# A change to a kernel

A Trainium2 kernel in Tile for eight cores. Each change is traced through the code before it is run; then its result is given, and at the end why.

## The inputs

From the reference program:

~~~python
kernel_name = 'mk_macaron_d1_jaxref_r8_d86179'
~~~

The reference program's inputs, by name, type and shape, before any split over the cores:

~~~text
L0_attn_x: bfloat16 [2, 1024, 128]
L0_attn_W_kv_down: bfloat16 [128, 128]
L0_attn_W_k_up: bfloat16 [128, 128]
L0_attn_W_v_up: bfloat16 [128, 128]
L0_attn_W_q: bfloat16 [128, 128]
L0_attn_W_q_rope: bfloat16 [128, 32]
L0_attn_W_k_rope: bfloat16 [128, 32]
L0_attn_W_o: bfloat16 [128, 128]
L0_ffn_gate_weight: bfloat16 [32, 128]
L0_ffn_gate_up_proj: bfloat16 [32, 192, 128]
L0_ffn_down_proj: bfloat16 [32, 128, 96]
~~~

## The kernel

This version passes the check below. Parts that the changes do not touch are left out, as marked.

~~~python
import numpy as np
import ml_dtypes
import concourse.bass as bass
from concourse import mybir
BF = mybir.dt.bfloat16
F = mybir.dt.float32
I32 = mybir.dt.int32
H = mybir.dt.float16
ACT = mybir.ActivationFunctionType
OP = mybir.AluOpType
AX = mybir.AxisListType
GROUPS = [list(range(8))]
P = 128
SCALE = 1.0 / float(np.sqrt(40.0))
BIG = -30000.0
SAFE = 60.0
# ... lines 17 to 20 left out
def _tables():
# ... lines 22 to 24 left out
    pcf = np.zeros((8, P, 264), np.float32)
    pcb = np.zeros((8, P, P), np.float32)
    il = np.arange(16)
    for c in range(8):
        t = 8 * np.arange(P) + c
        pcf[c, :, 0:128] = 1.0
        for base in (32, 96):
            for half in (0, 16):
                pcf[c, base + half:base + half + 16, 0:128] = cos[t].T
                pcf[c, base + half:base + half + 16, 128:256] = sin[t].T
        pcf[c, :, 256:264] = (np.arange(8) < c).astype(np.float32)[None, :]
# ... lines 36 to 50 left out
    cb[:, 148:276] = np.repeat(cb[:, 128:132], 32, axis=1)
    bf = ml_dtypes.bfloat16
    return pcf, pcb.astype(bf), cb.astype(bf)
class S:
    pass
def ln(nc, wk, x, xn, epst, mhalf):
    st = wk.tile([P, 6], F, name="ln_st")
    mv = wk.tile([P, 2], F, name="ln_mv")
    rs = wk.tile([P, 1], F, name="ln_rs")
    nc.vector.bn_stats(out=st[:], in_=x)
    nc.vector.bn_aggr(out=mv[:], in_=st[:])
    nc.gpsimd.tensor_scalar(out=rs[:], in0=mv[:, 1:2], scalar1=EPS, scalar2=None, op0=OP.add)
    nc.gpsimd.tensor_tensor(out=rs[:], in0=rs[:], in1=mhalf, op=OP.pow)
    nc.vector.tensor_scalar(out=xn, in0=x, scalar1=mv[:, 0:1], scalar2=rs[:], op0=OP.subtract, op1=OP.mult)
def load(tc, s, ins, cp):
    nc = tc.nc
    pcf_h, pcb_h, cb_h = [nc.inline_tensor(a, name=n) for a, n in zip(_tables(), ("t_pcf", "t_pcb", "t_cb"))]
    s.xb = cp.tile([P, 2, P], BF, name="xb")
    s.cb = cp.tile([P, 276], BF, name="cb")
    s.pcf = cp.tile([P, 264], F, name="pcf")
# ... lines 71 to 74 left out
    s.wd = cp.tile([P, P], BF, name="wd")
    s.up = cp.tile([P, 288], BF, name="up")
    s.wq = cp.tile([P, P], BF, name="wq")
    s.wqr = cp.tile([P, 32], BF, name="wqr")
    s.wop = cp.tile([P, 4, P], BF, name="wop")
    gu = ins["L0_ffn_gate_up_proj"]
    for g, eng in enumerate((nc.scalar, nc.sync)):
        eng.dma_start(out=s.wg[:, g, :, :], in_=gu[:, g * 96:(g + 1) * 96, :].rearrange("e (kj s) d -> e kj s d", s=3))
    pid = nc.sync.partition_id()
    nc.sync.dma_start(out=s.xb[:], in_=ins["L0_attn_x"].rearrange("b (i c) d -> i b c d", c=8)[:, :, bass.ds(pid, 1), :])
    s.warm = cp.tile([P, 1], F, name="warm")
    s.cf = cp.tile([P, P], F, name="cf")
    nc.vector.memset(s.warm[:], 0.0)
    nc.scalar.activation(out=s.warm[:], in_=s.warm[:], func=ACT.Silu)
# ... lines 89 to 100 stand in the diff
    nc.gpsimd.memset(s.mhalf[:], -0.5)
    nc.gpsimd.memset(s.cf[:], 1.0)
    nc.gpsimd.affine_select(out=s.cf[:], in_=s.cf[:], pattern=[[-1, P]], base=0, channel_multiplier=1, compare_op=OP.is_equal, fill=0.0)
    s.idt = cp.tile([P, P], BF, name="idt")
    nc.vector.tensor_copy(out=s.idt[:], in_=s.cf[:])
    s.one = cp.tile([P, P], BF, name="one")
    nc.vector.memset(s.one[:], 1.0)
    nc.vector.memset(s.wop[:].rearrange("p a b -> p (a b)").bitcast(F), 0.0)
    s.idb = s.idt[:]
    s.onesb = s.one[:]
    s.ub = s.cb[:, 0:128]
    s.mq = s.cb[:, 128:132]
    s.mrhs = s.cb[:, 132:148]
    s.mqx = s.cb[:, 148:276]
def load_late(tc, ins, s):
    wo = ins["L0_attn_W_o"].rearrange("(g h r) d -> h r g d", h=4, r=8)
    for h in range(4):
        tc.nc.sync.dma_start(out=s.wop[h * 32:h * 32 + 8, :, :], in_=wo[h])
def bcast(tc, dst, src, pat, view=None, stream=None):
    with tc.collective(replica_groups=GROUPS, shared_outs=[dst], sems=1, stream=stream) as cc:
        (recv,) = cc.sems
        n = cc.remote_dma_broadcast_einops(dst if view is None else view, src, remote_sem=recv, repeat=pat)
        cc.wait_inc(recv, n, acquire=[dst])
def route_local(nc, s, wk, ps, xnt32, mask, em, rec):
    pl = ps.tile([P, 32], F, tag="misc", name="pl")
# ... lines 126 to 133 left out
    nc.vector.tensor_tensor(out=mask, in0=rep[:], in1=lg[:], op=OP.not_equal)
# ... lines 135 to 137 left out
    nc.vector.tensor_scalar(out=nm[:], in0=m8[:, 0:1], scalar1=-0.5, scalar2=None, op0=OP.mult)
    nc.scalar.activation(out=th[:], in_=lg[:], func=ACT.Tanh, scale=0.5, bias=nm[:])
    nc.vector.tensor_scalar(out=td[:], in0=th[:], scalar1=-1.0, scalar2=1.0, op0=OP.mult, op1=OP.add)
    nc.vector.reciprocal(out=td[:], in_=td[:])
    nc.vector.scalar_tensor_tensor(out=td[:], in0=th[:], scalar=1.0, in1=td[:], op0=OP.add, op1=OP.mult)
    nc.vector.scalar_tensor_tensor(out=em, in0=td[:], scalar=1.0, in1=mask, op0=OP.mult, op1=OP.mult, accum_out=sm[:])
    nc.vector.reciprocal(out=rec, in_=sm[:])
    nc.vector.tensor_scalar(out=rec, in0=rec, scalar1=0.5, scalar2=None, op0=OP.mult)
def route_global(nc, s, wk, ps, mall, b, em, wexp):
    pp = ps.tile([P, 32], F, tag="misc", name="pp")
    seq = [(s.lm[:, r, :], mall(r, b)) for r in range(8)]
    if b:
        seq += [(s.onesb, mall(r, 0)) for r in range(8)]
    for k, (a, m) in enumerate(seq):
        nc.tensor.matmul(pp[:], lhsT=a, rhs=m, start=(k == 0), stop=(k == len(seq) - 1))
    wkx = wk.tile([P, 32, 4], H, name="wkx")
    nc.vector.scalar_tensor_tensor(out=wkx[:], in0=pp[:, :, None].to_broadcast([P, 32, 4]), scalar=127.5, in1=em[:, :, None].to_broadcast([P, 32, 4]), op0=OP.is_lt, op1=OP.mult)
    pe = ps.tile([P, P], F, tag="misc", name="pe")
    nc.tensor.matmul(pe[:], lhsT=wkx[:].rearrange("p e k -> p (e k)"), rhs=s.idb, start=True, stop=True)
    nc.scalar.copy(out=wexp, in_=pe[:])
def chunk_w(s, gu, j):
    return s.wt[:].rearrange("p r f -> p (r f)")[:, bass.ds(gu * 24 + j, P, step=48)]
def general(tc, s, outs):
    nc = tc.nc
    with tc.sbuf_pool(name="g_c", bufs=1) as gp, tc.sbuf_pool(name="g_w", bufs=2) as wk, tc.psum_pool(name="g_ps", bufs=2) as ps:
        xt = gp.tile([P, 2, P], F, name="g_x")
        nc.vector.tensor_copy(out=xt[:], in_=s.xb[:])
        def lnt(b, xnt, xnt32=None):
            xn = wk.tile([P, P], F, name="g_xn")
            ln(nc, wk, xt[:, b, :], xn[:], None, s.mhalf[:])
            pt = ps.tile([P, P], F, tag="misc", name="g_pt")
            nc.tensor.transpose(pt[:], xn[:], s.cf[:])
            nc.scalar.copy(out=xnt, in_=pt[:])
            if xnt32 is not None:
                nc.vector.tensor_copy(out=xnt32, in_=pt[:])
        def moe():
            mask = gp.tile([P, 2, 32], BF, name="g_mask")
            mall = gp.tile([P, 8, 2, 32], BF, name="g_mall")
            em = gp.tile([P, 2, 32], F, name="g_em")
            rec = gp.tile([P, 2], F, name="g_rec")
            xnt = gp.tile([P, 2, P], H, name="g_xnt")
            for b in range(2):
                x32 = wk.tile([P, P], F, name="g_x32")
                lnt(b, xnt[:, b, :], x32[:])
                route_local(nc, s, wk, ps, x32[:], mask[:, b, :], em[:, b, :], rec[:, b:b + 1])
            bcast(tc, mall[:], mask[:], "R p b e -> S p R b e")
            for b in range(2):
                wexp = wk.tile([P, P], H, name="g_wexp")
                route_global(nc, s, wk, ps, lambda r, bb: mall[:, r, bb, :], b, em[:, b, :], wexp[:])
                hw = wk.tile([P, 24, P], BF, name="g_hw")
                for j in range(24):
                    pgu = ps.tile([P, 2, P], F, tag="misc", name="g_pgu")
# ... lines 190 to 195 left out
                    nc.vector.tensor_mul(hw[:, j, :], h[:], wexp[:])
                po = ps.tile([P, P], F, tag="misc", name="g_po")
                for j in range(24):
                    nc.tensor.matmul(po[:], lhsT=hw[:, j, :], rhs=chunk_d(s, j), start=(j == 0), stop=(j == 23))
                nc.vector.scalar_tensor_tensor(out=xt[:, b, :], in0=po[:], scalar=rec[:, b:b + 1], in1=xt[:, b, :], op0=OP.mult, op1=OP.add)
        def attn():
# ... lines 202 to 204 left out
            nc.vector.reduce_sum(out=cv[:], in_=s.pcf[:, 256:264], axis=AX.X)
            nc.vector.tensor_scalar(out=iv[:], in0=iv[:], scalar1=cv[:], scalar2=-3.0e37, op0=OP.is_gt, op1=OP.mult)
            kl = gp.tile([P, 2, 2, P], H, name="g_kl")
            ql = gp.tile([P, 2, 2, P], H, name="g_ql")
            vl = gp.tile([P, 2, P], H, name="g_vl")
            ka = gp.tile([P, 8, 2, 2, P], H, name="g_ka")
            va = gp.tile([P, 8, 2, P], H, name="g_va")
            for b in range(2):
                xnt = wk.tile([P, P], H, name="g_xa")
                lnt(b, xnt[:])
                for base, dst in ((0, kl), (3, ql)):
                    pk = ps.tile([P, 3, P], F, tag="misc", name="g_pk")
                    for a in range(3):
                        nc.tensor.matmul(pk[:, a, :], lhsT=s.wkq[:, base + a, :], rhs=xnt[:], start=(a == 0), stop=(a == 2), skip_group_check=True)
                    ms = wk.tile([P, P], F, name="g_ms")
                    nk = wk.tile([P, 2, P], F, name="g_nk")
                    nc.vector.tensor_mul(ms[:], pk[:, 2, :], s.pcf[:, 128:256])
                    nc.vector.tensor_mul(nk[:], pk[:, 0:2, :], s.pcf[:, None, 0:128].to_broadcast([P, 2, P]))
                    nc.vector.tensor_add(dst[:, b], nk[:], ms[:, None, :].to_broadcast([P, 2, P]))
                pv = ps.tile([P, P], F, tag="misc", name="g_pv")
                nc.tensor.matmul(pv[:], lhsT=xnt[:], rhs=s.wv[:], start=True, stop=True)
                nc.scalar.copy(out=vl[:, b, :], in_=pv[:])
            bcast(tc, ka[:].rearrange("p r b a t -> p r (b a t)"), kl[:].rearrange("p b a t -> p (b a t)"), "R p f -> S p R f")
            bcast(tc, va[:].rearrange("p r b t -> p r (b t)"), vl[:].rearrange("p b t -> p (b t)"), "R p f -> S p R f")
            for b in range(2):
                at = wk.tile([P, 16, 32], BF, name="g_at")
                nc.vector.memset(at[:], 0.0)
                for h in range(16):
                    g, h4 = h // 4, h % 4
                    a, r0 = g // 2, (g % 2) * 64
                    qh = wk.tile([P, P], H, name="g_qh")
                    nc.vector.tensor_mul(qh[r0:r0 + 64], ql[r0:r0 + 64, b, a, :], s.mq[r0:r0 + 64, h4:h4 + 1].to_broadcast([64, P]))
                    sc = wk.tile([P, 8, P], F, name="g_sc")
                    for c4 in range(2):
                        pq = ps.tile([P, 4, P], F, tag="misc", name="g_pq")
                        nc.tensor.matmul(pq[:], lhsT=qh[r0:r0 + 64], rhs=ka[r0:r0 + 64, c4 * 4:c4 * 4 + 4, b, a, :], start=True, stop=True)
                        nc.vector.tensor_add(sc[:, c4 * 4:c4 * 4 + 4, :], pq[:], iv[:, c4 * 4:c4 * 4 + 4, :])
                    mx = wk.tile([P, 1], F, name="g_mx")
                    nc.vector.tensor_reduce(out=mx[:], in_=sc[:], axis=AX.XY, op=OP.max)
                    nc.vector.tensor_scalar(out=mx[:], in0=mx[:], scalar1=-1.0, scalar2=None, op0=OP.mult)
# ... lines 245 to 247 left out
                    pw = ps.tile([P, 8, P], BF, tag="misc", name="g_pw")
                    for c in range(8):
                        nc.tensor.transpose(pw[:, c, :], w[:, c, :], s.idb)
                    wt = wk.tile([P, 8, P], BF, name="g_wt")
                    nc.vector.tensor_copy(out=wt[:], in_=pw[:])
                    po = ps.tile([P, 8], F, tag="misc", name="g_pav")
# ... lines 254 to 256 left out
                    nc.vector.tensor_scalar(out=at[:, h, 0:8], in0=po[:], scalar1=sm[:], scalar2=None, op0=OP.mult)
                pa = ps.tile([P, 4, P], BF, tag="misc", name="g_pa")
                for g in range(4):
                    nc.tensor.transpose(pa[:, g, :], at[:, 4 * g:4 * g + 4, :].rearrange("p a b -> p (a b)"), s.idb)
                att = wk.tile([P, 4, P], BF, name="g_att")
                nc.vector.tensor_copy(out=att[:], in_=pa[:])
                po2 = ps.tile([P, P], F, tag="misc", name="g_po2")
# ... lines 264 to 269 left out
        for b in range(2):
            fb = wk.tile([P, P], BF, name="g_fb")
            fa = gp.tile([P, 8, P], BF, name=f"g_fa{b}")
            nc.vector.tensor_copy(out=fb[:], in_=xt[:, b, :])
            bcast(tc, fa[:], fb[:], "R p d -> S p R d")
            nc.sync.dma_start(out=outs[0][b].rearrange("(i c) d -> i c d", c=8), in_=fa[:])
def route_local(nc, s, wk, ps, xnt32, mask, em, rec):
    fin = route_mask(nc, s, wk, ps, xnt32, mask)
    fin(em, rec)
def route_mask(nc, s, wk, ps, xnt32, mask):
    pl = ps.tile([P, 32], F, tag="misc", name="pl")
    nc.tensor.matmul(pl[:], lhsT=xnt32, rhs=s.gt[:], start=True, stop=True)
    m8 = wk.tile([P, 8], F, name="m8")
    lg = wk.tile([P, 32], F, name="lg")
    rep = wk.tile([P, 32], F, name="rep")
    nc.vector.max(out=m8[:], in_=pl[:])
    nc.vector.tensor_copy(out=lg[:], in_=pl[:])
    nc.vector.match_replace(out=rep[:], in_to_replace=m8[:], in_values=lg[:], imm_value=-3.0e38)
    nc.vector.tensor_tensor(out=mask, in0=rep[:], in1=lg[:], op=OP.not_equal)
    def fin(em, rec):
        nm = wk.tile([P, 1], F, name="nm")
        th = wk.tile([P, 32], F, name="th")
        td = wk.tile([P, 32], F, name="td")
        sm = wk.tile([P, 1], F, name="sm")
        nc.vector.tensor_scalar(out=nm[:], in0=m8[:, 0:1], scalar1=-0.5, scalar2=None, op0=OP.mult)
        nc.scalar.activation(out=th[:], in_=lg[:], func=ACT.Tanh, scale=0.5, bias=nm[:])
        nc.vector.tensor_scalar(out=td[:], in0=th[:], scalar1=-1.0, scalar2=1.0, op0=OP.mult, op1=OP.add)
        nc.vector.reciprocal(out=td[:], in_=td[:])
        nc.vector.scalar_tensor_tensor(out=td[:], in0=th[:], scalar=1.0, in1=td[:], op0=OP.add, op1=OP.mult)
        nc.vector.scalar_tensor_tensor(out=em, in0=td[:], scalar=1.0, in1=mask, op0=OP.mult, op1=OP.mult, accum_out=sm[:])
        nc.vector.reciprocal(out=rec, in_=sm[:])
    return fin
def route_global(nc, s, wk, ps, mall, b, em, wexp):
    pp = ps.tile([P, 32], F, tag="misc", name="pp")
    ms = wk.tile([P, 8, 32], BF, name="msel")
    nc.vector.tensor_mul(ms[:], mall(slice(0, 8), b), s.ltx[:])
    seq = [(s.ub, mall(r, b)) for r in range(8)]
    if b:
        seq += [(s.onesb, mall(r, 0)) for r in range(8)]
    seq += [(s.idb, ms[:, r, :]) for r in range(8)]
    for k, (a, m) in enumerate(seq):
        nc.tensor.matmul(pp[:], lhsT=a, rhs=m, start=(k == 0), stop=(k == len(seq) - 1))
    wkx = wk.tile([P, 32, 4], H, name="wkx")
    nc.vector.scalar_tensor_tensor(out=wkx[:], in0=pp[:, :, None].to_broadcast([P, 32, 4]), scalar=127.5, in1=em[:, :, None].to_broadcast([P, 32, 4]), op0=OP.is_lt, op1=OP.mult)
    pe = ps.tile([P, P], F, tag="misc", name="pe")
    nc.tensor.matmul(pe[:], lhsT=wkx[:].rearrange("p e k -> p (e k)"), rhs=s.idb, start=True, stop=True)
    nc.scalar.copy(out=wexp, in_=pe[:])
# ... lines 317 to 320 left out
def rope_k(nc, wk, cs, n, m, out):
    ms = wk.tile([P, P], H, name="ms")
    nk = wk.tile([P, 2, P], H, name="nk")
    nc.vector.tensor_mul(ms[:], m, cs[:, 1, :])
    nc.vector.tensor_mul(nk[:], n, cs[:, 0:1, :].to_broadcast([P, 2, P]))
    for a in range(2):
        nc.vector.tensor_add(out(a), nk[:, a, :].rearrange("p (kb il) -> p kb il", il=16), ms[:].rearrange("p (kb il) -> p kb il", il=16))
def rope_q(nc, wk, cs, n, m, out):
    mq = wk.tile([P, P], H, name="mq")
    nq = wk.tile([P, 2, P], H, name="nq")
    nc.vector.tensor_mul(mq[:], m, cs[:, 1, :])
    nc.vector.tensor_mul(nq[:], n, cs[:, 0:1, :].to_broadcast([P, 2, P]))
    nc.vector.tensor_add(out, nq[:], mq[:, None, :].to_broadcast([P, 2, P]))
class Attention:
    def __init__(self, nc, tc, s, cp, wk, ps, cc, b, sems):
        self.nc, self.tc, self.s, self.wk, self.ps, self.cc, self.b = nc, tc, s, wk, ps, cc, b
        self.kl = cp.tile([P, 2, P], H, name=f"kl{b}")
        self.vl = cp.tile([P, P], H, name=f"vl{b}")
        self.ql = cp.tile([P, 2, P], H, name=f"ql{b}")
        self.qblk = cp.tile([P, 2, 4, P], H, name=f"qblk{b}")
        self.kall = [cp.tile([P, 8, P], H, name=f"kall{b}{a}") for a in range(2)]
# ... lines 342 to 349 stand in the diff
        for a in range(2):
            for kbs in ((0,), (1, 7), (2, 6), (3, 5)):
                self.tiles.append([(kb, a) for kb in kbs])
        self.tiles.append([(4, 0), (4, 1)])
        self.av = None
        self.live = {}
    def dsts(self):
        return [t[:] for t in (*self.kall, self.vall, self.sall)]
    def kview(self, a):
        return self.kl[:, a, :].rearrange("p (il kb) -> p kb il", kb=8)
    def send_k(self, a):
        gather(self.cc, self.sems[a], self.kall[a][:], self.kl[:, a, :], "R p f -> S p R f")
# ... lines 362 to 378 stand in the diff
                                      self.s.mqx.rearrange("p (h t) -> p h t", t=32)[:, :, None, :].to_broadcast([P, 4, 4, 32]))
# ... lines 380 to 386 stand in the diff
    def scores(self, n):
        nc, s = self.nc, self.s
        sc = self.ps.tile([P, 2, 512], F, tag="sc", name="sc", bufs=2)
        wt = self.wk.tile([P, 2, 512], BF, name="wt", bufs=3)
        lay, off = [], 0
        for kb, a in self.tiles[n]:
            nq = P - 16 * kb
            lay.append((kb, a, off, nq))
            off += 4 * nq
        for k, (kb, a, off, nq) in enumerate(lay):
            for gp in range(2):
                r = slice(64 * gp, 64 * gp + 64)
                o = sc[:, gp, off:off + 4 * nq].rearrange("p (h q) -> p h q", h=4)
                nc.tensor.matmul(o, lhsT=self.kall[a][:].rearrange("p r f -> p (r f)")[r, bass.ds(kb, P, step=8)], rhs=self.qblk[r, a, :, 16 * kb:P], start=(k == 0), stop=False, skip_group_check=True, tile_position=(64 * gp, 0))
        for k, (kb, a, off, nq) in enumerate(lay):
            for gp in range(2):
                r = slice(64 * gp, 64 * gp + 64)
                o = sc[:, gp, off:off + 4 * nq].rearrange("p (h q) -> p h q", h=4)
                nc.tensor.matmul(o[:, :, 0:16], lhsT=s.pcb[r, :], rhs=s.mrhs[r, None, :].to_broadcast([64, 4, 16]), start=False, stop=(k == len(lay) - 1), skip_group_check=True, tile_position=(64 * gp, 0))
        nc.scalar.activation(out=wt[:], in_=sc[:], func=ACT.Exp, scale=self.sct[:])
        self.live[n] = (wt, lay)
    def values(self, n):
        nc = self.nc
        wt, lay = self.live.pop(n)
        if self.av is None:
            self.av = self.ps.tile([P, 4, P], F, tag="av", name=f"av{self.b}", bufs=2)
        for k, (kb, a, off, nq) in enumerate(lay):
            for gp in range(2):
                g = 2 * a + gp
                for h in range(4):
                    nc.tensor.matmul(self.av[32 * h:32 * h + 32, g, 16 * kb:P], lhsT=self.vaug[:, kb, 4 * g + h, :], rhs=wt[:, gp, off + h * nq:off + (h + 1) * nq],
                                     start=(n == 0 and k == 0 and gp == 0), stop=(n == len(self.tiles) - 1 and k == len(lay) - 1 and gp == 1), skip_group_check=True, tile_position=(0, 32 * h))
    def finish(self, xin, xout):
        nc, s, wk = self.nc, self.s, self.wk
        t1 = wk.tile([P, 16, 32], F, name="t1")
        nc.vector.transpose(out=t1[:].rearrange("p a b -> p (a b)"), in_=self.av[:].rearrange("p a b -> p (a b)"))
        rc = wk.tile([P, 16], F, name="rc")
        nc.vector.reciprocal(out=rc[:], in_=t1[:, :, 8])
        nc.vector.tensor_mul(s.apad[:, :, 0:8], t1[:, :, 0:8], rc[:, :, None].to_broadcast([P, 16, 8]))
        at = wk.tile([P, 512], H, name="at")
        nc.vector.transpose(out=at[:], in_=s.apad[:].rearrange("p a b -> p (a b)"))
        po = self.ps.tile([P, P], F, tag="misc", name="pwo")
        for g in range(4):
            nc.tensor.matmul(po[:], lhsT=at[:, g * P:(g + 1) * P], rhs=s.wop[:, g, :], start=(g == 0), stop=(g == 3))
        nc.vector.tensor_add(xout, po[:], xin)
class Moe:
    def __init__(self, nc, s, cp, wk, ps, tag):
        self.nc, self.s, self.wk, self.ps = nc, s, wk, ps
        self.h = cp.tile([P, 24, P], H, name="h" + tag)
        self.hw = cp.tile([P, 24, P], H, name="hw" + tag)
        self.wexp = cp.tile([P, P], H, name="wexp" + tag)
        self.em = cp.tile([P, 32], F, name="em" + tag)
        self.rec = cp.tile([P, 1], F, name="rec" + tag)
        self.tag = tag
    def hidden(self, q, xnt, act=False):
        nc = self.nc
        pg = self.ps.tile([P, 2, 4, P], F, tag="sc", name="sc_gu", bufs=2)
        for gu in range(2):
            for j in range(4):
                nc.tensor.matmul(pg[:, gu, j, :], lhsT=chunk_w(self.s, gu, 4 * q + j), rhs=xnt, start=(j == 0), stop=(j == 3), skip_group_check=True)
        if act:
            sg = self.wk.tile([P, 4, P], H, name="sgh")
            uu = self.wk.tile([P, 4, P], H, name="uuh")
            nc.scalar.activation(out=sg[:], in_=pg[:, 0], func=ACT.Silu)
            nc.scalar.copy(out=uu[:], in_=pg[:, 1])
            nc.vector.tensor_mul(self.h[:, 4 * q:4 * q + 4, :], uu[:], sg[:])
        else:
            sg = self.wk.tile([P, 4, P], F, name="sg")
            nc.scalar.activation(out=sg[:], in_=pg[:, 0], func=ACT.Silu)
            nc.vector.tensor_mul(self.h[:, 4 * q:4 * q + 4, :], pg[:, 1], sg[:])
    def weigh(self, q, pool=False):
        (self.nc.gpsimd if pool else self.nc.vector).tensor_mul(self.hw[:, 4 * q:4 * q + 4, :], self.h[:, 4 * q:4 * q + 4, :], self.wexp[:, None, :].to_broadcast([P, 4, P]))
    def down(self, q):
        if q == 0:
            self.po = self.ps.tile([P, P], F, tag="misc", name="po")
        for j in range(4 * q, 4 * q + 4):
            self.nc.tensor.matmul(self.po[:], lhsT=self.hw[:, j, :], rhs=chunk_d(self.s, j), start=(j == 0), stop=(j == 23))
    def add(self, xin, xout):
        self.nc.vector.scalar_tensor_tensor(out=xout, in0=self.po[:], scalar=self.rec[:], in1=xin, op0=OP.mult, op1=OP.add)
def gather(cc, sem, dst, src, pat, view=None):
    n = cc.remote_dma_broadcast_einops(dst if view is None else view, src, remote_sem=sem, repeat=pat)
    cc.wait_inc(sem, n, acquire=[dst])
def fast(tc, s, ins, outs, cp, wk, ps):
    nc = tc.nc
    s.apad = cp.tile([P, 16, 32], H, name="apad")
    x1 = cp.tile([P, P], F, name="x1")
    x2 = cp.tile([P, P], F, name="x2")
    fb = [cp.tile([P, P], BF, name=f"fb{b}") for b in range(2)]
    fa = [cp.tile([P, 8, P], BF, name=f"fa{b}") for b in range(2)]
    s.wt = [cp.tile([P, 8, 256], BF, name=f"wt{k}") for k in range(3)]
    wtl = cp.tile([P, 3, 16, 2, 8], BF, name="wtl")
    s.dt = cp.tile([P, 24, P], BF, name="dt")
    dtp = cp.tile([P, 3, P], BF, name="dtp")
    s.gt = cp.tile([P, 32], F, name="gt")
# ... lines 481 to 488 stand in the diff
    def stats(x, tag):
        st = wk.tile([P, 6], F, name="ln_st")
        mv = cp.tile([P, 2], F, name="mv_" + tag)
        nc.vector.bn_stats(out=st[:], in_=x)
        nc.vector.bn_aggr(out=mv[:], in_=st[:])
        return mv
    def rstd(mv, tag):
        rs = cp.tile([P, 1], F, name="rs_" + tag)
        nc.gpsimd.tensor_scalar(out=rs[:], in0=mv[:, 1:2], scalar1=EPS, scalar2=None, op0=OP.add)
        nc.gpsimd.tensor_tensor(out=rs[:], in0=rs[:], in1=s.mhalf[:], op=OP.pow)
        return rs
    def norm(x, mv, rs):
        xn = wk.tile([P, P], F, name="xn")
        nc.vector.tensor_scalar(out=xn[:], in0=x, scalar1=mv[:, 0:1], scalar2=rs[:], op0=OP.subtract, op1=OP.mult)
        return xn
    def flip(xn):
        pt = ps.tile([P, P], F, tag="misc", name="ptx")
        nc.tensor.transpose(pt[:], xn[:], s.cf[:])
        return pt
    def f16(pt, tag, copy):
        xnt = cp.tile([P, P], H, name="xnt_" + tag)
        copy(out=xnt[:], in_=pt[:])
        return xnt
    def f32(pt, tag):
        x32 = cp.tile([P, P], F, name="x32_" + tag)
        nc.vector.tensor_copy(out=x32[:], in_=pt[:])
        return x32
    def emit(b, sem):
        gather(cc, sem, fa[b][:], fb[b][:], "R p d -> S p R d")
        nc.sync.dma_start(out=outs[0][b].rearrange("(i c) d -> i c d", c=8), in_=fa[b][:])
    a1 = Attention(nc, tc, s, cp, wk, ps, None, 1, None)
    a0 = Attention(nc, tc, s, cp, wk, ps, None, 0, None)
    shared = [t[:] for t in (*s.wt, s.dt, *mall, *fa)] + a1.dsts() + a0.dsts()
    dtl = nc.dram_tensor("down_t", [P, 3, P], BF)
    with tc.collective(replica_groups=GROUPS, shared_outs=shared, sems=16) as cc, tc.manual_schedule():
        S = list(cc.sems)
        a1.cc = a0.cc = cc
        a1.sems, a0.sems = S[8:12], S[12:16]
        load(tc, s, ins, cp)
# ... lines 528 to 534 stand in the diff
            for g in range(2):
# ... lines 536 to 549 stand in the diff
        pd = ps.tile([P, 3, P], BF, tag="misc", name="pd")
# ... lines 551 to 589 stand in the diff
            for a in range(3):
                nc.tensor.matmul(pk[:, a, :], lhsT=s.wkq[:, a, :], rhs=xnt, start=(a == 0), stop=False, skip_group_check=True)
            nc.tensor.matmul(pk[:, 3, :], lhsT=xnt, rhs=s.wv[:], start=False, stop=True, skip_group_check=True)
            return pk
        def queries(xnt):
            pq = ps.tile([P, 3, P], F, tag="misc", name="pq")
# ... lines 596 to 681 stand in the diff
        wsq = cp.tile([P, 2], F, name="wsq")
        ones32 = cp.tile([P, P], F, name="ones32")
# ... lines 684 to 736 stand in the diff
        m3.weigh(5)
        m3.down(4)
# ... lines 739 to 744 stand in the diff
    with tc.sbuf_pool(name="cp", bufs=1) as cp:
        with tc.sbuf_pool(name="wk", bufs=2) as wk, tc.psum_pool(name="ps", bufs=2) as ps:
            s = S()
            fine = fast(tc, s, ins, outs, cp, wk, ps)
        flag = nc.values_load(fine[0:1, 0:1], min_val=0, max_val=1)
        with tc.If(flag < 1):
            general(tc, s, outs)
~~~

## The check

Each version is built for the chip and then run in the instruction-level simulator with its race detector on. The run must end, and the outputs must be finite and agree with the reference within bounds. A version can fail by a data race, a semaphore race, a deadlock, NaN or inf, wrong values, a read of memory that it has not written, or a refusal by the build. The simulator fills memory that was never written with NaN and refuses most reads of bytes that still belong to an earlier tile. Tile gives a tile its slot at its first write; tiles of one tag take their slots in the order in which the code first writes them, while other ready work may be reordered; a deadlock over slots is found when the kernel is built.

## Change 1, to the kernel above

~~~diff
--- before.py
+++ after.py
@@ -89,12 +89,12 @@
     nc.scalar.dma_start(out=s.gw[:], in_=ins["L0_ffn_gate_weight"][:, :])
     nc.scalar.dma_start(out=s.dn[:], in_=ins["L0_ffn_down_proj"].rearrange("e d f -> d e f"))
     nc.scalar.dma_start(out=s.cb[:], in_=cb_h[:, :])
+    nc.scalar.dma_start(out=s.wq[:], in_=ins["L0_attn_W_q"][:, :])
     nc.sync.dma_start(out=s.pcf[:], in_=pcf_h[bass.ds(pid, 1), :, :].rearrange("o p w -> (o p) w"))
     nc.sync.dma_start(out=s.wd[:], in_=ins["L0_attn_W_kv_down"][:, :])
     nc.sync.dma_start(out=s.up[:, 0:128], in_=ins["L0_attn_W_k_up"][:, :])
     nc.sync.dma_start(out=s.up[:, 128:256], in_=ins["L0_attn_W_v_up"][:, :])
     nc.sync.dma_start(out=s.up[:, 256:288], in_=ins["L0_attn_W_k_rope"][:, :])
-    nc.sync.dma_start(out=s.wq[:], in_=ins["L0_attn_W_q"][:, :])
     nc.sync.dma_start(out=s.wqr[:], in_=ins["L0_attn_W_q_rope"][:, :])
     nc.sync.dma_start(out=s.pcb[:], in_=pcb_h[bass.ds(pid, 1), :, :].rearrange("o p w -> (o p) w"))
     s.mhalf = cp.tile([P, 1], F, name="mhalf")
@@ -342,8 +342,9 @@
         self.vall = cp.tile([P, 8, P], H, name=f"vall{b}")
         self.vaug = cp.tile([P, 8, 16, 32], H, name=f"vaug{b}")
         self.st = cp.tile([P, 4], F, name=f"st{b}")
-        self.sall = cp.tile([P, 8, 4], F, name=f"sall{b}")
-        self.smx = cp.tile([P, 4], F, name=f"smx{b}")
+        self.ns = 3 if b else 1
+        self.sall = cp.tile([P, 8, self.ns], F, name=f"sall{b}")
+        self.smx = cp.tile([P, self.ns], F, name=f"smx{b}")
         self.sct = cp.tile([P, 1], F, name=f"sct{b}")
         self.sems = sems
         self.tiles = []
@@ -362,17 +363,19 @@
     def send_v(self):
         gather(self.cc, self.sems[2], self.vall[:], self.vl[:].rearrange_multi_partition("(kb il) d -> kb il d", il=16), "R kb il d -> S R il kb d",
                view=self.vall[:].rearrange_multi_partition("(r il) kb d -> r il kb d", il=16))
-    def square(self, k):
-        if k == 0:
-            self.sq = self.wk.tile([P, 4, P], BF, name="sq")
+    def norms(self, k, eng):
+        nc = self.nc
         src = (self.kl, self.ql)[k]
-        self.nc.gpsimd.tensor_mul(self.sq[:, 2 * k:2 * k + 2, :], src[:], src[:])
-    def norms(self):
-        self.pn = self.ps.tile([P, 4, P], F, tag="misc", name="pn")
-        self.nc.tensor.matmul(self.pn[:], lhsT=self.s.onesb, rhs=self.sq[:], start=True, stop=True)
+        sq = self.wk.tile([P, 2, P], BF, name="sq")
+        eng.tensor_mul(sq[:], src[:], src[:])
+        pn = self.ps.tile([P, 2, P], F, tag="misc", name="pn")
+        nc.tensor.matmul(pn[:], lhsT=self.s.onesb, rhs=sq[:], start=True, stop=True)
+        return pn
+    def largest(self, k, pn):
+        k = self.ns if k else 0
+        self.nc.vector.tensor_reduce(out=self.st[:, k:k + 1], in_=pn[:], axis=AX.XY, op=OP.max)
     def send_stats(self):
-        self.nc.vector.tensor_reduce(out=self.st[:, 0:2], in_=self.pn[:].rearrange("p (k a) t -> p k a t", k=2), axis=AX.XY, op=OP.max)
-        gather(self.cc, self.sems[3], self.sall[:], self.st[:], "R p f -> S p R f")
+        gather(self.cc, self.sems[3], self.sall[:], self.st[:, 0:self.ns], "R p f -> S p R f")
     def spread_q(self):
         for a in range(2):
             self.nc.vector.tensor_mul(self.qblk[:, a].rearrange("p h (x t) -> p h x t", t=32), self.ql[:, a, :].rearrange("p (x t) -> p x t", t=32)[:, None].to_broadcast([P, 4, 4, 32]),
@@ -380,7 +383,7 @@
     def bound(self):
         nc = self.nc
         nc.vector.tensor_reduce(out=self.smx[:], in_=self.sall[:].rearrange("p r f -> p f r"), axis=AX.X, op=OP.max)
-        nc.vector.tensor_scalar(out=self.sct[:], in0=self.smx[:, 0:1], scalar1=self.smx[:, 1:2], scalar2=SAFE * SAFE, op0=OP.mult, op1=OP.is_le)
+        nc.vector.tensor_scalar(out=self.sct[:], in0=self.smx[:, 0:1], scalar1=self.st[:, self.ns:self.ns + 1], scalar2=SAFE * SAFE, op0=OP.mult, op1=OP.is_le)
     def fill_v(self):
         for half in range(2):
             self.nc.gpsimd.tensor_copy(out=self.vaug[:, 4 * half:4 * half + 4, :, 0:8], in_=self.vall[:, 4 * half:4 * half + 4, :].rearrange("p k (h r) -> p k h r", r=8))
@@ -481,8 +484,8 @@
     s.ltx = cp.tile([P, 8, 32], BF, name="ltx")
     s.wkq = cp.tile([P, 6, P], H, name="wkq")
     s.wv = cp.tile([P, P], H, name="wv")
-    mask = [cp.tile([P, 32], BF, name=f"mask{k}") for k in range(2)]
-    mall = [cp.tile([P, 8, 32], BF, name=f"mall{k}") for k in range(2)]
+    mask = [cp.tile([P, 32 + k], BF, name=f"mask{k}") for k in range(2)]
+    mall = [cp.tile([P, 8, 32 + k], BF, name=f"mall{k}") for k in range(2)]
     m1, m3 = (Moe(nc, s, cp, wk, ps, k) for k in "13")
     at = {}
     ones = float(np.array([0x3C003C00], np.uint32).view(np.float32)[0])
@@ -528,7 +531,6 @@
         nc.vector.memset(s.apad[:].rearrange("p a b -> p (a b)").bitcast(F), 0.0)
         nc.vector.memset(s.wkq[:, 2, :], 0.0)
         nc.vector.memset(s.wkq[:, 5, :], 0.0)
-        nc.vector.memset(a0.st[:, 2:4], 0.0)
         nc.gpsimd.memset(a1.vaug[:].rearrange("p a b c -> p (a b c)").bitcast(F), ones)
         def wflip(k, copy):
             pw = ps.tile([P, 2, 16, 8], BF, tag="misc", name="pw")
@@ -536,14 +538,21 @@
                 nc.tensor.transpose(pw[:, g, :, :].rearrange("p a b -> p (a b)"), s.wg[:, g, k, :], s.idb)
             copy(out=wtl[:, k].rearrange("p e g j -> p g e j"), in_=pw[:])
             gather(cc, S[k], s.wt[k][:], wtl[:, k].rearrange("p e g j -> p (e g j)"), "R p f -> S p R f")
+        dw = ps.tile([P, 4, P], F, tag="av", name="dw", bufs=2)
+        def keep_warm(n):
+            for k in range(n):
+                nc.tensor.matmul(dw[:, 0, :], lhsT=s.idb, rhs=s.idb, start=True, stop=True)
+        keep_warm(9)
         wflip(0, nc.vector.tensor_copy)
         mva = stats(s.xb[:, 0, :], "a")
         rsa = rstd(mva, "a")
         wflip(1, nc.scalar.copy)
+        keep_warm(4)
         wflip(2, nc.scalar.copy)
         pg = ps.tile([P, 32], BF, tag="misc", name="pg")
         nc.tensor.transpose(pg[:], s.gw[:], s.idb[0:32, 0:32])
         nc.scalar.copy(out=s.gt[:], in_=pg[:])
+        keep_warm(6)
         mvc = stats(s.xb[:, 1, :], "c")
         rsc = rstd(mvc, "c")
         dnv = s.dn[:].rearrange("p e f -> p (e f)")
@@ -551,39 +560,43 @@
         for k in range(3):
             nc.tensor.transpose(pd[:, k, :], dnv[:, bass.ds(k, P, step=3)], s.idb)
         nc.scalar.mul(out=dtp[:], in_=pd[:], mul=0.5)
+        keep_warm(3)
         wdt = cp.tile([P, P], BF, name="wdt")
         pw = ps.tile([P, P], BF, tag="misc", name="pwd")
         nc.tensor.transpose(pw[:], s.wd[:], s.idb)
         nc.scalar.copy(out=wdt[:], in_=pw[:])
+        keep_warm(8)
         xa = norm(s.xb[:, 0, :], mva, rsa)
         pt = flip(xa)
         xnta = f16(pt, "a", nc.scalar.copy)
-        x32a = f32(pt, "a")
+        x32a = f32(flip(xa), "a")
         xc = norm(s.xb[:, 1, :], mvc, rsc)
+        nc.vector.tensor_reduce(out=a1.st[:, 1:3], in_=wtl[:].rearrange("p s e g j -> p g (s e) j"), axis=AX.XY, op=OP.max, apply_absolute_value=True)
         nc.sync.dma_start(out=dtl[:, :, :], in_=dtp[:])
         load_late(tc, ins, s)
+        nc.gpsimd.tensor_copy(out=s.ltx[:], in_=s.pcf[:, 256:264, None].to_broadcast([P, 8, 32]))
+        cs = s.pcf[:, 0:256].rearrange("p (k t) -> p k t", k=2)
+        cs16 = cp.tile([P, 2, P], H, name="cs16")
+        nc.gpsimd.tensor_copy(out=cs16[:], in_=cs)
+        kv = s.wkq[:].rearrange("p a (c r) -> p a c r", r=64)
+        nc.gpsimd.tensor_scalar(out=kv[:, 3:5, :, 0:32], in0=s.wq[:].rearrange("p (a c r) -> p a c r", a=2, c=2), scalar1=SCALE, scalar2=None, op0=OP.mult)
         fin1 = route_mask(nc, s, wk, ps, x32a[:], mask[0][:])
+        gather(cc, S[4], mall[0][:], mask[0][:], "R p e -> S p R e")
         m1.hidden(0, xnta[:])
-        nc.gpsimd.tensor_copy(out=s.ltx[:], in_=s.pcf[:, 256:264, None].to_broadcast([P, 8, 32]))
-        gather(cc, S[4], mall[0][:], mask[0][:], "R p e -> S p R e")
         pc = flip(xc)
         xntc = f16(pc, "c", nc.scalar.copy)
         pf = ps.tile([P, 288], F, tag="misc", name="pf")
         nc.tensor.matmul(pf[:], lhsT=wdt[:], rhs=s.up[:], start=True, stop=True)
-        kv = s.wkq[:].rearrange("p a (c r) -> p a c r", r=64)
-        nc.gpsimd.tensor_scalar(out=kv[:, 3:5, :, 0:32], in0=s.wq[:].rearrange("p (a c r) -> p a c r", a=2, c=2), scalar1=SCALE, scalar2=None, op0=OP.mult)
         for a in range(2):
             nc.gpsimd.tensor_scalar(out=kv[:, 3 + a, :, 32:64], in0=s.wqr[:, None, :].to_broadcast([P, 2, 32]), scalar1=SCALE, scalar2=None, op0=OP.mult)
         nc.gpsimd.tensor_scalar(out=kv[:, 5, :, 32:48], in0=s.wqr[:, None, 16:32].to_broadcast([P, 2, 16]), scalar1=-SCALE, scalar2=None, op0=OP.mult)
         nc.gpsimd.tensor_scalar(out=kv[:, 5, :, 48:64], in0=s.wqr[:, None, 0:16].to_broadcast([P, 2, 16]), scalar1=SCALE, scalar2=None, op0=OP.mult)
-        cs = s.pcf[:, 0:256].rearrange("p (k t) -> p k t", k=2)
-        cs16 = cp.tile([P, 2, P], H, name="cs16")
-        nc.gpsimd.tensor_copy(out=cs16[:], in_=cs)
+        m1.hidden(1, xnta[:])
         nc.scalar.copy(out=kv[:, 0:2, :, 0:32], in_=pf[:, 0:128].rearrange("p (a c r) -> p a c r", a=2, c=2))
         nc.scalar.copy(out=kv[:, 0:2, :, 32:64], in_=pf[:, None, None, 256:288].to_broadcast([P, 2, 2, 32]))
-        nc.vector.tensor_scalar(out=kv[:, 2, :, 32:48], in0=pf[:, None, 272:288].to_broadcast([P, 2, 16]), scalar1=-1.0, scalar2=None, op0=OP.mult)
-        nc.vector.tensor_copy(out=kv[:, 2, :, 48:64], in_=pf[:, None, 256:272].to_broadcast([P, 2, 16]))
-        nc.vector.tensor_copy(out=s.wv[:], in_=pf[:, 128:256])
+        nc.scalar.mul(out=kv[:, 2, :, 32:48], in_=pf[:, None, 272:288].to_broadcast([P, 2, 16]), mul=-1.0)
+        nc.scalar.copy(out=kv[:, 2, :, 48:64], in_=pf[:, None, 256:272].to_broadcast([P, 2, 16]))
+        nc.scalar.copy(out=s.wv[:], in_=pf[:, 128:256])
         fin1(m1.em[:], m1.rec[:])
         def keys(xnt):
             pk = ps.tile([P, 4, P], F, tag="misc", name="pk")
@@ -596,86 +609,81 @@
             for a in range(3):
                 nc.tensor.matmul(pq[:, a, :], lhsT=s.wkq[:, 3 + a, :], rhs=xnt, start=(a == 0), stop=(a == 2), skip_group_check=True)
             return pq
-        m1.hidden(1, xnta[:])
+        m1.hidden(2, xnta[:], act=True)
         pk = keys(xntc[:])
         pk16 = cp.tile([P, 3, P], H, name="pk16")
         nc.scalar.copy(out=pk16[:], in_=pk[:, 0:3, :])
         nc.scalar.copy(out=a1.vl[:], in_=pk[:, 3, :])
-        pq = queries(xntc[:])
-        pq16 = cp.tile([P, 3, P], H, name="pq16")
-        nc.scalar.copy(out=pq16[:], in_=pq[:])
+        m1.hidden(3, xnta[:])
         rope_k(nc, wk, cs16, pk16[:, 0:2, :], pk16[:, 2, :], a1.kview)
         gather(cc, S[3], s.dt[:], dtl[:, :, :].rearrange("(q j) k d -> q (j k) d", j=8), "R q a d -> S R q a d", view=s.dt[:].rearrange_multi_partition("(r q) a d -> r q a d", q=16))
         a1.send_k(0)
         a1.send_k(1)
         a1.send_v()
-        a1.square(0)
-        m1.hidden(2, xnta[:], act=True)
-        rope_q(nc, wk, cs16, pq16[:, 0:2, :], pq16[:, 2, :], a1.ql[:])
-        a1.square(1)
-        nc.vector.tensor_reduce(out=a1.st[:, 2:4], in_=wtl[:].rearrange("p s e g j -> p g (s e) j"), axis=AX.XY, op=OP.max, apply_absolute_value=True)
-        m1.hidden(3, xnta[:])
-        a1.norms()
-        a1.send_stats()
+        pq = queries(xntc[:])
+        pq16 = cp.tile([P, 3, P], H, name="pq16")
+        nc.scalar.copy(out=pq16[:], in_=pq[:])
         route_global(nc, s, wk, ps, lambda r, _: mall[0][:, r, :], 0, m1.em[:], m1.wexp[:])
         m1.hidden(4, xnta[:], act=True)
+        pn = a1.norms(0, nc.gpsimd)
         m1.weigh(0)
         m1.weigh(1, pool=True)
         m1.hidden(5, xnta[:])
         nc.scalar.activation(out=s.warm[:], in_=s.warm[:], func=ACT.Exp)
-        a1.spread_q()
         m1.weigh(2)
         m1.weigh(3, pool=True)
+        a1.largest(0, pn)
+        a1.send_stats()
         m1.weigh(4)
         m1.weigh(5)
+        for q in range(6):
+            m1.down(q)
+        rope_q(nc, wk, cs16, pq16[:, 0:2, :], pq16[:, 2, :], a1.ql[:])
+        pn = a1.norms(1, nc.vector)
+        a1.fill_v()
+        a1.spread_q()
+        a1.largest(1, pn)
         a1.bound()
-        for q in range(4):
-            m1.down(q)
         a1.scores(0)
-        m1.down(4)
-        m1.down(5)
+        m1.add(s.xb[:, 0, :], x1[:])
         a1.scores(1)
-        a1.fill_v()
-        m1.add(s.xb[:, 0, :], x1[:])
         mvd = stats(x1[:], "d")
         rsd = rstd(mvd, "d")
         nc.gpsimd.memset(a0.vaug[:].rearrange("p a b c -> p (a b c)").bitcast(F), ones)
         a1.values(0)
-        a1.scores(2)
         xd = norm(x1[:], mvd, rsd)
         pt = flip(xd)
         xntd = f16(pt, "d", nc.vector.tensor_copy)
-        a1.values(1)
+        a1.scores(2)
         pk = keys(xntd[:])
         pq = queries(xntd[:])
-        nc.scalar.copy(out=a0.vl[:], in_=pk[:, 3, :])
+        a1.values(1)
         a1.scores(3)
         rope_k(nc, wk, cs, pk[:, 0:2, :], pk[:, 2, :], a0.kview)
-        a0.send_v()
         a0.send_k(0)
         a0.send_k(1)
-        a0.square(0)
+        pn = a0.norms(0, nc.vector)
+        nc.scalar.copy(out=a0.vl[:], in_=pk[:, 3, :])
+        a0.largest(0, pn)
+        a0.send_stats()
+        a0.send_v()
+        rope_q(nc, wk, cs, pq[:, 0:2, :], pq[:, 2, :], a0.ql[:])
         a1.values(2)
-        rope_q(nc, wk, cs, pq[:, 0:2, :], pq[:, 2, :], a0.ql[:])
-        nc.vector.tensor_mul(a0.sq[:, 2:4, :], a0.ql[:], a0.ql[:])
-        a0.norms()
         a1.scores(4)
-        a0.send_stats()
+        pn = a0.norms(1, nc.vector)
         a0.spread_q()
+        a0.largest(1, pn)
+        a0.bound()
+        nc.vector.tensor_copy(out=mask[1][:, 32:33], in_=a0.sct[:])
         a0.fill_v()
         a1.values(3)
         a1.scores(5)
         a1.values(4)
         a1.scores(6)
         a1.values(5)
-        a1.scores(7)
+        a0.scores(0)
         a1.values(6)
-        a1.scores(8)
-        a0.bound()
-        a0.scores(0)
-        a1.values(7)
         a0.scores(1)
-        a1.values(8)
         mn = cp.tile([P, 4], F, name="mn")
         fine0 = cp.tile([P, 1], F, name="fine0")
         fine = cp.tile([P, 1], I32, name="fine")
@@ -684,53 +692,51 @@
         def filled(k):
             pc = ps.tile([P, 32], F, tag="misc", name="pc")
             for r in range(8):
-                nc.tensor.matmul(pc[:], lhsT=s.onesb, rhs=mall[k][:, r, :], start=(r == 0), stop=(r == 7))
+                nc.tensor.matmul(pc[:], lhsT=s.onesb, rhs=mall[k][:, r, 0:32], start=(r == 0), stop=(r == 7))
             nc.vector.tensor_reduce(out=mn[:, k:k + 1], in_=pc[:], axis=AX.X, op=OP.min)
         nc.gpsimd.memset(ones32[:], 1.0)
         for n in range(9):
             a0.values(n)
             if n < 7:
                 a0.scores(n + 2)
-            if n == 1:
-                a1.finish(s.xb[:, 1, :], fb[1][:])
-                emit(1, S[7])
+            else:
+                a1.scores(n)
             if n == 3:
                 filled(0)
-                nc.vector.tensor_mul(wsq[:], a1.smx[:, 2:4], a1.smx[:, 2:4])
+                nc.vector.tensor_mul(wsq[:], a1.smx[:, 1:3], a1.smx[:, 1:3])
             if n == 5:
                 pw2 = ps.tile([P, 2], F, tag="misc", name="pw2")
                 nc.tensor.matmul(pw2[:], lhsT=ones32[:], rhs=wsq[:], start=True, stop=True)
                 nc.vector.tensor_copy(out=wsq[:], in_=pw2[:])
-                nc.vector.tensor_mul(mn[:, 2:3], a0.sct[:], a1.sct[:])
                 nc.vector.tensor_scalar(out=mn[:, 3:4], in0=wsq[:, 0:1], scalar1=wsq[:, 1:2], scalar2=(60000.0 / 128.0) ** 2, op0=OP.mult, op1=OP.is_le)
-                nc.vector.tensor_mul(mn[:, 2:3], mn[:, 2:3], mn[:, 3:4])
-                nc.vector.scalar_tensor_tensor(out=fine0[:], in0=mn[:, 0:1], scalar=127.5, in1=mn[:, 2:3], op0=OP.is_ge, op1=OP.mult)
+                nc.vector.scalar_tensor_tensor(out=fine0[:], in0=mn[:, 0:1], scalar=127.5, in1=mn[:, 3:4], op0=OP.is_ge, op1=OP.mult)
+                nc.vector.tensor_mul(mask[1][:, 32:33], a0.sct[:], a1.sct[:])
+        a0.finish(x1[:], x2[:])
         nc.scalar.activation(out=s.warm[:], in_=s.warm[:], func=ACT.Silu)
-        a0.finish(x1[:], x2[:])
         mve = stats(x2[:], "e")
         rse = rstd(mve, "e")
+        a1.values(7)
+        a1.values(8)
         xe = norm(x2[:], mve, rse)
         pt = flip(xe)
         xnte = f16(pt, "e", nc.scalar.copy)
-        x32e = f32(pt, "e")
-        fin3 = route_mask(nc, s, wk, ps, x32e[:], mask[1][:])
+        x32e = f32(flip(xe), "e")
+        fin3 = route_mask(nc, s, wk, ps, x32e[:], mask[1][:, 0:32])
         gather(cc, S[5], mall[1][:], mask[1][:], "R p e -> S p R e")
         m3.hidden(0, xnte[:])
         m3.hidden(1, xnte[:], act=True)
         fin3(m3.em[:], m3.rec[:])
+        route_global(nc, s, wk, ps, lambda r, _: mall[1][:, r, 0:32], 0, m3.em[:], m3.wexp[:])
         m3.hidden(2, xnte[:])
-        route_global(nc, s, wk, ps, lambda r, _: mall[1][:, r, :], 0, m3.em[:], m3.wexp[:])
+        m3.weigh(0)
         m3.hidden(3, xnte[:], act=True)
-        m3.weigh(0)
         m3.weigh(1, pool=True)
-        filled(1)
         m3.weigh(2)
         m3.hidden(4, xnte[:], act=True)
         m3.down(0)
         m3.down(1)
         m3.down(2)
         m3.weigh(3)
-        nc.vector.tensor_scalar(out=fine[:], in0=mn[:, 1:2], scalar1=127.5, scalar2=fine0[:], op0=OP.is_ge, op1=OP.mult)
         m3.hidden(5, xnte[:])
         m3.down(3)
         m3.weigh(4)
@@ -739,6 +745,12 @@
         m3.down(5)
         m3.add(x2[:], fb[0][:])
         emit(0, S[6])
+        a1.finish(s.xb[:, 1, :], fb[1][:])
+        emit(1, S[7])
+        filled(1)
+        nc.vector.tensor_reduce(out=mn[:, 2:3], in_=mall[1][:, :, 32:33], axis=AX.XY, op=OP.min)
+        nc.vector.tensor_mul(mn[:, 2:3], mn[:, 2:3], fine0[:])
+        nc.vector.tensor_scalar(out=fine[:], in0=mn[:, 1:2], scalar1=127.5, scalar2=mn[:, 2:3], op0=OP.is_ge, op1=OP.mult)
     return fine
 def kernel(tc, ins, outs):
     nc = tc.nc
~~~

### Trace

1. Hunks in order.
- Load of `s.wq` moves from the sync to the scalar queue.
- `Attention` gets `ns` (3 for a1, 1 for a0); `sall` is `[P,8,ns]`, `smx` is `[P,ns]`.
- `square`/`norms` become `norms(k, eng)` plus `largest(k, pn)`, with `sq` and `pn` `[P,2,P]`, `pn` under tag `misc`.
- `bound` reads `st[:, ns]`.
- `mask[1]` and `mall[1]` get a column 32.
- The memset of `a0.st` goes. `dw` (tag `av`) and `keep_warm` arrive.
- `flip` is done twice for xa and xe. `cs16`, part of `kv` and the gather on `S[4]` move up; some `pf` copies go to ScalarE.
- a1 statistics, `rope_q`, `fill_v` and `bound` are reordered, and likewise a0's.
- `a1.scores(7)`/`(8)` move to trips 7 and 8 of the a0 loop, with their `values` after it. `a1.finish`, `emit(1)`, `filled(1)` and `fine` go to the end.

2. Statistics columns. For a1, the weight reduce writes `a1.st[:, 1:3]`, `largest(0)` writes column 0, and `largest(1)` has k = ns = 3, the last column of `[P,4]`. The gather sends `st[:, 0:3]` into `[P,8,3]`, all written before `send_stats`. For a0, column 0 is sent and column 1 stays local. The removed memset covered columns 2:4 of a0, which nothing reads now. `a1.smx[:, 1:3]` for `wsq` matches the new columns 1 and 2. No NaN byte is sent.

3. Is the bound still valid when q is local? `sct` = global k maximum times this core's q maximum, compared with SAFE². A core's scores use only its own q, so its scale is right. All cores must agree on `general`, though: the flag goes in `mask[1][:, 32:33]`, written at trip 5 by `tensor_mul(..., a0.sct[:], a1.sct[:])`, before `gather(cc, S[5], ...)`. `tensor_reduce(out=mn[:, 2:3], in_=mall[1][:, :, 32:33], ... OP.min)` combines the eight. `fine0` now holds counts times weight check, both equal on all cores. The agreement is preserved.

4. Column 32 shapes. `route_mask` gets `mask[1][:, 0:32]`, and the lambda gives `mall[1][:, r, 0:32]`, with `slice(0, 8)` yielding `[P,8,32]` against `ltx`. Row r starts at 66r bytes, a multiple of 2; the Trainium skill asks only element alignment of an SBUF operand, so bf16 matmul reads are legal. `filled` also slices to 32. The einops pattern has 33 elements on both sides.

5. PSUM space: `sc` is 4 KiB, two banks, times 2; `av` one bank times 2; `misc` one times 2: 4 + 2 + 2 = 8 banks, unchanged. Tag `av` now carries dw, av1, av0. dw's last write is the `keep_warm(8)` before `xa`, av1 is first written in `a1.values(0)`, and av0 takes dw's slot much later. `keep_warm` reads `s.idb`, set in `load`. The dw results are never read.

6. `misc` in a1's stretch. `pn` of `norms(0)` comes after route_global's pp and pe, and `largest(0, pn)` ends it before `down(0)` opens `po`. Then po and the second pn hold the two slots; `largest(1, pn)` and `m1.add` free them before `flip(xd)`. No third tile is needed.

7. `misc` in a0's stretch. After pt, `pk` and `pq` take both slots. `pn = a0.norms(0, nc.vector)` is written next, yet `pq` is read until `rope_q` and `pk` until `nc.scalar.copy(out=a0.vl[:], in_=pk[:, 3, :])`, both later in the code. Can this deadlock? The pn matmul on TensorE waits for pk's release: `rope_k` (VectorE, earlier in the code) and the vl copy (ScalarE). The vl copy needs `keys`, rope_k's reads of the shared bank and, before it on ScalarE, the Exp of `a1.scores(3)`, whose matmuls precede pn on TensorE. None needs pn. On VectorE the order is rope_k, sq multiply, largest; only largest waits for pn. So the queues have no cycle. The slot rule orders first writes within a tag, and the vl copy is no first write of `misc`, so it may go ahead as ready work. The exact behaviour of `manual_schedule` is not visible; under a strict whole-program order the copy would come too late. That remains the leading risk. The a0 `norms(1)` pn comes after `rope_q` frees pq and takes a free slot.

8. `wt` has 3 slots. Before the loop the live set is a0.0 and a0.1, after `a1.values(6)`. Trip 0: values(0), scores(2). Trip 6: values(6), scores(8). Trip 7: values(7), a1.scores(7). Trip 8: values(8), a1.scores(8). Then `a1.values(7)`, `(8)` pop them. At most two or three are live. `self.live` is per object, so n does not clash.

9. Accumulation in av1: start only at n == 0 and stop at n == 8, still in sequence, in its own bank; av0's `start` clears a different bank. `a1.finish` follows `values(8)`. `s.apad` is shared: a0.finish reads it in its transpose before a1.finish writes it, an order Tile tracks. Lanes 8 and up stay zero.

10. Moved reads. `a1.fill_v` precedes `a1.values(0)`, after `send_v`. `rope_q` uses `pq16`, copied earlier. `m1.down` follows all six `weigh`. `m3.weigh(0)` follows `route_global`, which follows `fin3`. `cs16` and `kv` read `pcf` and `wq`, both loaded. `pf` copies precede `keys`. `xa` is read twice while held in a two-slot tag whose other tile is `xc`.

11. Semaphores: each of S[0] to S[15] still serves one gather; the order of sends changes alike on all cores. GpSimd reads of `vall` come after that core's own `send_v`, so no core waits on a peer that waits on it. ScalarE may read `pf` in PSUM, and the GpSimd operands added (kl, pcf, wq) are in SBUF.

12. Weighing: no uninitialised read, no wrong flag and no unordered access was found. The riskiest new access is a0's `pn` write while pk and pq hold both `misc` slots; `nc.scalar.copy(out=a0.vl[:], in_=pk[:, 3, :])`, independent of pn on ScalarE, closes it. The forecast is a pass, with a slot deadlock at build as the main alternative.

Verdict before the run: it passes the check (chance of passing: 71 in 100).

### Result

The version passed the check.

## Why change 1 passed

A near version read memory that it had not written, or went out of bounds:

~~~text
concourse.bass_interp.WorkerFailure: Worker process crashed during simulation: 4 (exit code 1), 5 (exit code 1), 6 (exit code 1), 7 (exit code 1), 8 (exit code 1)
Worker 4 raised RuntimeError: Attempt to read data for sbuf tensor sct1_145 (id: 48) accessed memory that's uninitialized
(The other workers' errors are in this exception's `raised`, and on stderr.)
~~~

From that version to this one:

~~~diff
--- before.py
+++ after.py
@@ -643,7 +643,7 @@
         a1.fill_v()
         a1.spread_q()
-        a1.scores(0)
         a1.largest(1, pn)
         a1.bound()
+        a1.scores(0)
         m1.add(s.xb[:, 0, :], x1[:])
         a1.scores(1)
~~~

The easiest place to break is the order of `a1.bound()` and `a1.scores(0)`. `scores` ends in `nc.scalar.activation(out=wt[:], in_=sc[:], func=ACT.Exp, scale=self.sct[:])`, and the only writer of `a1.sct` is the `tensor_scalar` in `bound`. The change makes `bound` need the local q maximum in `self.st[:, self.ns:self.ns + 1]`, so the chain is `rope_q`, `norms(1, ...)`, `largest(1, pn)`, `bound`, `scores`.

This version writes `a1.largest(1, pn)`, `a1.bound()`, then `a1.scores(0)`, so the scale has a producer before its first reader. For the other batch, `a0.bound()` precedes `a0.scores(0)`.

The near version had `a1.scores(0)` ahead of both lines. The message names the SBUF tensor `sct1_145`, which matches `name=f"sct{b}"` with b = 1, and says it was uninitialized; the Exp of `scores(0)` is the only read of it that the near version places before `bound`. Rule, from the code and the message: a dependence runs from an earlier written access to a later one, so a read written before any writer waits for nothing. `bound` after it cannot help that first read.

On a chip. No chip run of this version is shown, and a pass in the simulator leaves that open.

The trace in hindsight. The forecast was right, but the decisive order went unchecked. Step 3 gives the formula of `sct` and its use as a flag; step 10 lists moved reads without the Exp's `scale=self.sct[:]`. The trace therefore closes many risks but not the one that broke the near version. 

Recounted: 9 tiles, 66-byte rows, and 8 PSUM banks agree; at most two `wt` tiles are live at once, inside step 8's "two or three" and the three slots. Step 7 rests partly on unseen behaviour of `manual_schedule`; the pass settles that no slot deadlock was found there. Step 12's "no uninitialised read" holds, though without a check of `sct`.

To carry over. When a reordering moves a producer chain, as here where the bound came to need the local q maximum, find each use of the result, activation scale operands included, and check that the writing call stands before the first call that reads it.
